# A change to a kernel

A Trainium2 kernel in raw Bass. Each change is traced through the code before it is run; then its result is given, and at the end why.

## The inputs

From the reference program:

~~~python
kernel_name = 'mk_conv_preact_d2_conv_nchw256_r4_3fde74'
~~~

The reference program's inputs, by name, type and shape:

~~~text
x: float32 [32, 64, 56, 56]
L0_conv_w1: float32 [32, 32, 3, 3]
L0_conv_w2: float32 [32, 32, 3, 3]
L0_conv_g1: float32 [32]
L0_conv_b1: float32 [32]
L0_conv_g2: float32 [64]
L0_conv_b2: float32 [64]
L0_conv_g3: float32 [32]
L0_conv_b3: float32 [32]
L1_conv_dw_w: float32 [64, 1, 3, 3]
L1_conv_dw_b: float32 [64]
L1_conv_om_w: float32 [216, 64]
L1_conv_om_b: float32 [216]
L1_conv_vp_w: float32 [64, 64]
L1_conv_vp_b: float32 [64]
L1_conv_op_w: float32 [64, 64]
~~~

## The kernel

This version passes the check below. Parts that the changes do not touch are left out, as marked.

~~~python
from contextlib import ExitStack
import numpy as np
import concourse.bass as bass
from concourse import mybir
f32 = mybir.dt.float32
i32 = mybir.dt.int32
bf16 = mybir.dt.bfloat16
ALU = mybir.AluOpType
ACT = mybir.ActivationFunctionType
AX = mybir.AxisListType
H = W = 56
HW = H * W
C = 64
CO = 32
S = 2
HH = H // 2
HALF = HH * W
TAPS = 9
PARTS = 3
CR = 7
NCH = HH // CR
CN = CR * W
PW = W + 2
NXB = 3
EPS = 1e-5
# ... lines 26 to 31 left out
BR = 4
NT = H // BR
TN = BR * W
# ... lines 35 to 50 left out
TP = 2 * W
TILES = HW // TP
VP = W + 5
W3 = OMC + 3 * C + TAPS + 1
G1, B1, G2A, G2B, B2A, B2B, G3, B3 = range(8)
def wait(eng, sem, value):
    if not isinstance(value, int) or value > 0:
        eng.wait_ge(sem, value)
def l0_passes(nc, x, w1t, w2t, par, con, l1_d, l2_d, x3_d, ab3, pairs):
    ctx = ExitStack()
    with ctx:
        def sb(name, shape, dt=f32):
            return ctx.enter_context(nc.sbuf_tensor(name, shape, dt))
        def sem(name):
            return ctx.enter_context(nc.semaphore(name))
        wf = sb("wf", [128, TAPS, S * CO])
        wr = sb("wr", [128, TAPS, S * CO])
        wb = sb("wb", [128, 2, PARTS, TAPS, S * CO], bf16)
        prm = sb("prm", [128, 8])
        avg = sb("avg", [128, 3, 128])
# ... lines 71 to 77 stand in the diff
        mv = sb("mv", [128, 2, 2])
        rhs = sb("rhs", [128, 2, 2])
        gs = sb("gs", [128, 2, 4, 2])
        eps = sb("eps", [128, 2])
        spare = sb("spare", [128, 1])
        half = sb("half", [128, 2])
# ... lines 84 to 87 left out
        st_l = sb("st_l", [128, pairs, NCH, BN_F])
        sc = sb("sc", [128, 40])
        vv = sb("vv", [128, 8, pairs])
        aff = sb("aff", [128, pairs, 4])
        af = sb("af", [128, 2, 4])
# ... lines 93 to 99 stand in the diff
            for h in range(2):
                for s in range(S):
                    at = 64 * h + CO * s
                    eng.dma_start(
                        xt[at:at + CO, buf(p), :, :].rearrange("p a t f -> p (a t) f"),
                        x[S * p + s, :, h * HALF:(h + 1) * HALF].rearrange("(g t c) f -> c g t f", g=2, t=2),
                    ).then_inc(done, 16)
        def x_of(p, t):
            return xt[:, buf(p), t, :].rearrange("p a f -> p (a f)")
        def rows(ap):
# ... lines 110 to 120 stand in the diff
                    for h in range(2):
                        r = HH * h + CR * c + k // 3
                        mm = pe.matmul(cv[c][64 * h:64 * h + 64, 0:CN], wb[:, layer, j, k, :],
                                       cin[:, u, r:r + CR, k % 3:k % 3 + W],
                                       start=(k == 0 and j == 0), stop=(k == TAPS - 1 and j == PARTS - 1))
            mm.then_inc(done, 1)
# ... lines 127 to 140 stand in the diff
                sp.dma_start(prm[:, :], par).then_inc(par_in, 16)
                sp.dma_start(avg[:, :, :], con).then_inc(par_in, 16)
                sp.wait_ge(w_zero, 1)
                for t in range(2):
# ... lines 145 to 150 stand in the diff
                        for q in range(2):
                            at = 64 * t + CO * s + 16 * q
# ... lines 153 to 213 stand in the diff
            def _(dve):
                def channel_stats(p, i, u):
                    dve.wait_ge(x_in[u], NX * i + NX)
                    for t in range(2):
                        for c in range(NCH):
                            b = dve.bn_stats(bx[:, t, c, :], x_of(p, t)[:, CN * c:CN * (c + 1)])
                    b.then_inc(bx_ok, 1)
                    dve.wait_ge(bx_ok, p + 1)
# ... lines 222 to 224 left out
                    b.then_inc(mv_ok, 1)
                    dve.wait_ge(mv_ok, p + 1)
                    dve.tensor_copy(rhs[:, :, 0], mv[:, :, 0])
                    dve.tensor_tensor(rhs[:, :, 1], mv[:, :, 0], mv[:, :, 0], ALU.mult).then_inc(sq_ok, 1)
                    dve.wait_ge(sq_ok, p + 1)
                    dve.tensor_tensor(rhs[:, :, 1], rhs[:, :, 1], mv[:, :, 1], ALU.add).then_inc(rhs_ok, 1)
                def group_stats(p, u):
                    gp = ps[:, 0:4].rearrange("p (t k) -> p t k", t=2)
                    dve.wait_ge(grp_ok, p + 1)
                    dve.tensor_copy(st_c[:, bass.ts(p, 1), :, :].rearrange("p a t k -> p (a t) k"), rhs[:, :, :])
                    dve.tensor_copy(gs[:, u, 0, :], gp[:, :, 0])
                    dve.tensor_scalar(gs[:, u, 3, :], gp[:, :, 0], -1.0, None, ALU.mult).then_inc(neg_ok, 1)
                    dve.wait_ge(neg_ok, p + 1)
                    dve.tensor_tensor(gs[:, u, 1, :], gs[:, u, 0, :], gs[:, u, 3, :], ALU.mult).then_inc(m2_ok, 1)
                    dve.wait_ge(m2_ok, p + 1)
                    dve.tensor_tensor(gs[:, u, 1, :], gs[:, u, 1, :], gp[:, :, 1], ALU.add).then_inc(var_ok, 1)
                def leaky(p, u):
                    dve.wait_ge(evac_ok, NCH * (p + 1))
                    dve.scalar_tensor_tensor(out=lt[:, u, :], in0=lt[:, u, :], scalar=SLOPE, in1=lt[:, u, :],
                                             op0=ALU.mult, op1=ALU.max).then_inc(leaky_ok, 1)
                def moments(p, u):
                    dve.wait_ge(leaky_ok, p + 1)
                    for c in range(NCH):
                        dve.bn_stats(st_l[:, bass.ts(p, 1), c, :].rearrange("p a f -> p (a f)"),
                                     lt[:, u, CN * c:CN * (c + 1)])
                    dve.scalar_tensor_tensor(out=junk[:, :], in0=x_of(p, 0), scalar=gs[:, u, 0, 0:1],
                                             in1=lt[:, u, :], op0=ALU.subtract, op1=ALU.mult,
                                             accum_out=cross[:, u:u + 1]).then_inc(cross_ok, 1)
                    dve.wait_ge(rstd_ok, p + 1)
                    dve.tensor_copy(st_g[:, bass.ts(p, 1), :, :].rearrange("p a k t -> p (a k) t"), gs[:, u, :, :])
                    dve.wait_ge(cross_ok, p + 1)
                    dve.tensor_copy(st_x[:, bass.ts(p, 1)], cross[:, u:u + 1]).then_inc(used_ok, 1)
                    dve.wait_ge(used_ok, p + 1)
                def step(p, i, u, last):
                    if not last:
                        channel_stats(p + 1, i + u, 1 - u)
                        group_stats(p + 1, 1 - u)
                    leaky(p, u)
# ... lines 263 to 268 stand in the diff
                step(pairs - 2, pairs // 2 - 1, 0, False)
                step(pairs - 1, pairs // 2 - 1, 1, True)
            @block.gpsimd
            def _(pool):
                def rstd(p, u):
                    pool.wait_ge(var_ok, p + 1)
                    pool.tensor_tensor(gs[:, u, 2, :], gs[:, u, 1, :], eps[:, :], ALU.add).then_inc(eps_ok, 1)
                    pool.wait_ge(eps_ok, p + 1)
                    pool.tensor_tensor(gs[:, u, 2, :], gs[:, u, 2, :], half[:, :], ALU.pow).then_inc(rstd_ok, 1)
                with pool.Fori(0, pairs // 2) as i:
                    for u in range(2):
                        rstd(2 * i + u, u)
            @block.scalar
# ... lines 282 to 292 stand in the diff
                    for c in range(NCH):
                        if c == 2 and not last:
                            signs(p + 1, i + u, 1 - u)
                        evacuate(act, u, c, conv_ok, NCH * p + c + 1, evac_ok)
                signs(0, 0, 0)
                with act.Fori(0, pairs // 2 - 1) as i:
                    for u in range(2):
                        step(2 * i + u, i, u, False)
                step(pairs - 2, pairs // 2 - 1, 0, False)
                step(pairs - 1, pairs // 2 - 1, 1, True)
            @block.tensor
            def _(pe):
                def groups(p):
                    pe.wait_ge(rhs_ok, p + 1)
# ... lines 307 to 313 stand in the diff
                        wait(pe, evac_ok, NCH * (p - 1) + c + 1)
                        conv_chunk(pe, 0, u, c, conv_ok)
                groups(0)
                step(0, 0, 0, False)
# ... lines 318 to 323 left out
        fold, avg_ok, bvar_ok, beps_ok, brstd_ok = map(sem, ("fold", "avg_ok", "bvar_ok", "beps_ok", "brstd_ok"))
# ... lines 325 to 327 left out
        with nc.Block() as block:
            @block.vector
            def _(dve):
                then = steps(dve, fold)
# ... lines 332 to 342 left out
                for t, mean, square in ((0, MA, EA), (1, MB, EB)):
                    cm, ce = st_c[:, :, t, 0], st_c[:, :, t, 1]
                    gm, gr = st_g[:, :, 0, t], st_g[:, :, 2, t]
                    tt(vv[:, 0, :], cm, gm, ALU.subtract)
# ... lines 347 to 362 left out
                for out, a, b, e in ((V1, ML, ML, EL), (COV, ML, MA, ELA), (V2A, MA, MA, EA), (V2B, MB, MB, EB)):
                    tt(c(T0), m(a), m(b), ALU.mult)
                    tt(c(out), m(e), c(T0), ALU.subtract)
# ... lines 366 to 381 left out
                tt(c(KA), q(B2A), c(T0), ALU.subtract)
                tt(c(T0), m(MB), c(SCB), ALU.mult)
                tt(c(KB), q(B2B), c(T0), ALU.subtract)
# ... lines 385 to 390 left out
            def _(pe):
                pe.wait_ge(fold, 4 + 2 * 12 + 3)
                pe.matmul(ps[:, 0:7], avg[:, 1, :], sc[:, 0:7], start=True, stop=True).then_inc(avg_ok, 1)
            @block.gpsimd
            def _(pool):
                def rstd(out, var):
                    pool.tensor_scalar(sc[:, out:out + 1], sc[:, var:var + 1], EPS, None, ALU.add).then_inc(beps_ok, 1)
                    n[0] += 1
                    pool.wait_ge(beps_ok, n[0])
                    pool.tensor_tensor(sc[:, out:out + 1], sc[:, out:out + 1], half[:, 0:1], ALU.pow).then_inc(brstd_ok, 1)
                n = [0]
                pool.wait_ge(bvar_ok, 1)
                rstd(R1, V1)
# ... lines 404 to 412 stand in the diff
            "af_ok", "ta_ok", "x3a_ok", "x3b_ok", "sign2_ok", "conv2_ok", "evac2_ok", "leaky2_ok", "stat2_ok"))
        NL = 2 * 16
        with nc.Block() as block:
            @block.sync
            def _(sp):
# ... lines 418 to 426 stand in the diff
                            sp.dma_start(
                                x3_d[S * p + s, :, h * HALF:(h + 1) * HALF].rearrange("(o t) f -> o t f", t=2),
# ... lines 429 to 458 stand in the diff
                    sp.wait_ge(x3_out[u], NX * (pairs // 2))
                    sp.wait_ge(l2_out[u], NL * (pairs // 2))
            @block.vector
            def _(dve):
# ... lines 463 to 468 stand in the diff
                                             in1=lin[:, u, :], op0=ALU.mult, op1=ALU.add).then_inc(x3a_ok, 1)
                def leaky(p, i, u):
                    dve.wait_ge(evac2_ok, NCH * (p + 1))
                    dve.scalar_tensor_tensor(out=lt[:, u, :], in0=lt[:, u, :], scalar=SLOPE, in1=lt[:, u, :],
                                             op0=ALU.mult, op1=ALU.max).then_inc(leaky2_ok, 1)
                    dve.wait_ge(leaky2_ok, p + 1)
                    for c in range(NCH):
                        b = dve.bn_stats(st_l[:, bass.ts(p, 1), c, :].rearrange("p a f -> p (a f)"),
                                         lt[:, u, CN * c:CN * (c + 1)])
                    b.then_inc(stat2_ok, 1)
                    dve.wait_ge(stat2_ok, p + 1)
                def step(p, i, u, last):
                    if not last:
                        x3a(p + 1, i + u, 1 - u)
                    leaky(p, i, u)
# ... lines 484 to 490 left out
            def _(act):
                def x3_and_signs(p, i, u):
                    act.wait_ge(l1_in[u], 16 * i + 16)
                    act.wait_ge(af_ok, p + 1)
                    act.activation(lin[:, u, :], lin[:, u, :], ACT.Identity, scale=sc[:, ALPHA:ALPHA + 1],
                                   bias=af[:, u, 1:2]).then_inc(ta_ok, 1)
                    settle(act)
                    act.wait_ge(x_in2[u], NX * i + NX)
                    act.activation(x_of(p, 1), x_of(p, 1), ACT.Identity, scale=af[:, u, 2:3],
# ... lines 500 to 511 stand in the diff
                        if c == 1 and not last:
                            x3_and_signs(p + 1, i + u, 1 - u)
                        evacuate(act, u, c, conv2_ok, NCH * p + c + 1, evac2_ok)
                x3_and_signs(0, 0, 0)
                with act.Fori(0, pairs // 2 - 1) as i:
                    for u in range(2):
                        step(2 * i + u, i, u, False)
                step(pairs - 2, pairs // 2 - 1, 0, False)
                step(pairs - 1, pairs // 2 - 1, 1, True)
# ... lines 521 to 527 stand in the diff
                step(0, 0, 0)
                step(1, 0, 1)
                with pe.Fori(1, pairs // 2) as i:
                    for u in range(2):
                        step(2 * i + u, i, u)
        fold3, avg3_ok, var3_ok, eps3_ok, rstd3_ok = map(sem, ("fold3", "avg3_ok", "var3_ok", "eps3_ok", "rstd3_ok"))
        M3, E3, V3, R3, A3, K3 = range(6)
        with nc.Block() as block:
            @block.vector
            def _(dve):
                then = steps(dve, fold3)
# ... lines 539 to 546 left out
                dve.tensor_tensor(c(V3), c(E3), c(V3), ALU.subtract).then_inc(var3_ok, 1)
# ... lines 548 to 550 left out
                then(dve.tensor_tensor(c(K3), prm[:, B3:B3 + 1], c(K3), ALU.subtract))
# ... lines 552 to 554 left out
            def _(pe):
                pe.wait_ge(fold3, 4)
                pe.matmul(ps[:, 0:2], avg[:, 1, :], sc[:, M3:E3 + 1], start=True, stop=True).then_inc(avg3_ok, 1)
                pe.wait_ge(fold3, 9)
                pe.matmul(ps[:, 0:2], avg[:, 2, :], sc[:, A3:K3 + 1], start=True, stop=True).then_inc(avg3_ok, 1)
            @block.gpsimd
            def _(pool):
                pool.wait_ge(var3_ok, 1)
                pool.tensor_scalar(sc[:, R3:R3 + 1], sc[:, V3:V3 + 1], EPS, None, ALU.add).then_inc(eps3_ok, 1)
                pool.wait_ge(eps3_ok, 1)
                pool.tensor_tensor(sc[:, R3:R3 + 1], sc[:, R3:R3 + 1], half[:, 0:1], ALU.pow).then_inc(rstd3_ok, 1)
def l1_pass(nc, x, x3_d, l2_d, ab3, flag, con3, wts3, omb, vpb, w_d, v_d, out, pairs):
    ctx = ExitStack()
    with ctx:
        def sb(name, shape, dt=f32):
            return ctx.enter_context(nc.sbuf_tensor(name, shape, dt))
        def sem(name):
            return ctx.enter_context(nc.semaphore(name))
# ... lines 573 to 583 left out
        xp = sb("xp", [128, PW * PW + 8])
# ... lines 585 to 599 left out
        eps = sb("eps3", [128, 2])
# ... lines 601 to 609 left out
        image = xp[:, 0:PW * PW].rearrange("p (r w) -> p r w", w=PW)
# ... lines 611 to 614 left out
        con_in, cleared3, band_clear, shifts, lines_in = map(sem, ("con3_in", "cleared3", "band_clear", "shifts", "lines_in"))
        with nc.Block() as block:
            @block.sync
            def _(sp):
                sp.dma_start(cst[:, :, :], con3).then_inc(con_in, 16)
                sp.dma_start(wts[:, :], wts3).then_inc(con_in, 16)
                sp.dma_start(ombt[:, :], omb).then_inc(con_in, 16)
                for k in range(2):
                    sp.dma_start(vbt[:, k, :], vpb).then_inc(con_in, 16)
                sp.wait_ge(band_clear, 1)
                for u in range(2):
                    sp.dma_start(w_d[u, :].rearrange("(l z) -> l z", z=LINE), abuf[:, u, 0, 0:LINE]).then_inc(lines_in, 16)
                sp.wait_ge(con_in, 5 * 16)
                sp.wait_ge(lines_in, 2 * 16)
            @block.vector
            def _(dve):
                dve.memset(abuf[:, :, :, :], 0.0).then_inc(band_clear, 1)
                dve.memset(smat[:, :, :], 0.0).then_inc(shifts, 1)
                dve.wait_ge(con_in, 5 * 16)
                dve.wait_ge(shifts, 1)
                for e in range(CT):
                    c = 2 - e
                    lo, hi = max(0, c), min(W, W + c)
                    for s in range(S):
                        ins = dve.tensor_copy(smat[:, e, XL * s + lo:XL * s + hi], cst[:, 1, XL * s + lo - c:XL * s + hi - c])
                ins.then_inc(shifts, 1)
                dve.wait_ge(shifts, 2)
            @block.gpsimd
            def _(pool):
                pool.memset(xp[:, :], 0.0)
                pool.memset(omin[:, :, :, :], 0.0)
                pool.memset(vbd[:, :, :, :, :, :, :], 0.0)
                pool.memset(l2h[:, :, :], 0.0)
                pool.memset(eps[:, 0:1], EPS)
                pool.memset(eps[:, 1:2], -0.5)
                pool.memset(minus1[:, :], -1.0)
                pool.memset(far[:, :], 0.0).then_inc(cleared3, 1)
                pool.wait_ge(cleared3, 1)
        xl_in = [sem("xl_in0"), sem("xl_in1")]
        b3_ok, y_ok, bn3_ok, mv3_ok, sq3_ok, rh3_ok, neg3_ok, sq4_ok, vr3_ok, ep3_ok, rs3_ok, nb3_ok, xp_ok = map(sem, (
            "b3_ok", "y_ok", "bn3_ok", "mv3_ok", "sq3_ok", "rh3_ok", "neg3_ok", "sq4_ok", "vr3_ok", "ep3_ok", "rs3_ok",
            "nb3_ok", "xp_ok"))
        tap_ok, dw1_ok, dw2_ok, dw3_ok, dw_ok = map(sem, ("tap_ok", "dw1_ok", "dw2_ok", "dw3_ok", "dw_ok"))
        om_ready, om_ok, abs_ok, hat_ok, mh_ok, pr_ok, mg1_ok, mg_ok = map(sem, (
            "om_ready", "om_ok", "abs_ok", "hat_ok", "mh_ok", "pr_ok", "mg1_ok", "mg_ok"))
        win_ok, wst_ok, amat_ok, accs_ok, misc_ready, misc_ok, carried, passed = map(sem, (
            "win_ok", "wst_ok", "amat_ok", "accs_ok", "misc_ready", "misc_ok", "carried", "passed"))
        act_passed = sem("act_passed")
        rows_ok = sem("rows_ok")
        w_out, a_in, v_out = ([sem(f"{n}{u}") for u in range(2)] for n in ("w_out", "a_in", "v_out"))
        vb_in = [sem(f"vb_in{u}") for u in range(VSLOT)]
        out_ok = [sem(f"out_ok{k}") for k in range(PIECES)]
# ... lines 667 to 670 left out
        NORM_ROWS = H // 4
        STORE_AT = {6: (0, 0), 9: (0, 1), 13: (0, 2), 2: (1, 3)}
        def near(i, j, n, first, last):
            if (last and j + n >= NT) or (first and j + n < 0):
# ... lines 675 to 678 left out
        def norm_needed(j):
            return min(H - 1, BR * (j + 1)) // NORM_ROWS
        def phase(i, j):
            return NT * i + j + 5
        with nc.Block() as block:
            @block.sync
            def _(sp):
                def load_piece(q, k):
                    at = slice(PIECE * k, PIECE * (k + 1))
                    wait(sp, y_ok, 2 * (PIECES * q + k - 1))
                    sp.sem_inc(passed)
                    wait(sp, out_ok[k], 16 * (q - 1))
# ... lines 691 to 698 left out
                def store_piece(q, k):
                    at = slice(PIECE * k, PIECE * (k + 1))
# ... lines 701 to 704 left out
                def read_weights(i, j):
# ... lines 706 to 708 left out
                    wait(sp, amat_ok, NT * i + j - 1)
                    lines = w_d[u, :]
                    for b in range(W // 8):
# ... lines 712 to 715 left out
                def write_values(i, j):
# ... lines 717 to 719 left out
                    wait(sp, vb_in[(j - 2) % VSLOT], 4 * 16 * (2 * i + (j - 2) // VSLOT + 1))
                    sp.dma_start(v_d[u, :].rearrange("(l z) -> l z", l=LANES), vsb[:, u, :, :, :].rearrange("l g c z -> l (g c z)")).then_inc(v_out[u], 16)
                def read_values(i, j):
# ... lines 723 to 725 left out
                    wait(sp, amat_ok, NT * i + j - VSLOT + 2)
                    rows = v_d[u, :]
                    for g in range(GS):
                        src = bass.AP(rows.tensor, rows.offset + BR * 2 * G * g, [[BR * C, 32], [32 * BR * C, 2 * S], [1, BR * 2 * G]])
                        to = vbd[g:g + 125:4, :, :, j % VSLOT, g, :, :].rearrange("p s b c z -> p (s b) (c z)")
                        sp.dma_start(to, src).then_inc(vb_in[j % VSLOT], 16)
                def step(i, j, first, last):
                    n = near(i, j, 2, first, last)
                    if n:
                        read_values(*n)
                    n = near(i, j, 3, first, last)
                    if n:
                        write_values(*n)
                    read_weights(i, j)
                    if j in STORE_AT:
                        back, k = STORE_AT[j]
                        if not (first and back):
                            store_piece(i - back, k)
                    if j in LOAD_AT:
                        ahead, k = LOAD_AT[j]
                        if i + ahead < pairs:
                            load_piece(i + ahead, k)
# ... lines 748 to 762 left out
            def _(dve):
                def sum_half(q, h):
                    k, at = h // 2, slice(BNP * h, BNP * (h + 1))
                    part = slice(BNP * (h % 2), BNP * (h % 2 + 1))
# ... lines 767 to 792 left out
                def copy_values(i, j):
                    u = j % 2
                    wait(dve, v_out[u], 16 * turn(i, j))
# ... lines 796 to 809 left out
                def mask_hats(i, j):
                    wait(dve, pr_ok, 3 * (NT * i + j))
# ... lines 812 to 815 left out
                def products(i, j):
                    t = NT * i + j
                    wait(dve, win_ok, t - 1)
                    dve.wait_ge(mh_ok, t + 1)
                    for a, slots in ((1, slice(1, 4)), (0, slice(0, 11, 5)), (2, slice(8, 3, -2))):
# ... lines 821 to 836 left out
                def step(i, j, first, last):
                    n = near(i, j, 2, first, last)
                    if n:
                        copy_om(*n)
                    n = near(i, j, 1, first, last)
                    if n:
                        mask_hats(*n)
                        products(*n)
                    if not last:
                        if j < HALVES:
                            sum_half(i + 1, j)
                        if j == STATS_AT:
                            channel_stats(i + 1)
                    read_misc(phase(i, j), i + 1 if j == GROUPS_AT and not last else None,
                              near(i, j, 4, first, last), near(i, j, -2, first, last))
# ... lines 852 to 871 left out
            def _(pool):
                def deviation(q):
                    pool.wait_ge(vr3_ok, q + 1)
                    wait(pool, xp_ok, 4 * q)
                    pool.tensor_tensor(g3[:, 2:3], g3[:, 1:2], eps[:, 0:1], ALU.add).then_inc(ep3_ok, 1)
                    pool.wait_ge(ep3_ok, q + 1)
                    pool.tensor_tensor(g3[:, 2:3], g3[:, 2:3], eps[:, 1:2], ALU.pow).then_inc(rs3_ok, 1)
                    pool.wait_ge(rs3_ok, q + 1)
                    pool.tensor_tensor(g3[:, 3:4], g3[:, 0:1], g3[:, 2:3], ALU.mult).then_inc(nb3_ok, 1)
                def depthwise(i, j):
# ... lines 882 to 888 left out
                    wait(pool, om_ready, n - 1)
                    pool.wait_ge(dw3_ok, n + 1)
                    pool.tensor_tensor(omin[:, j % 2, :, 0:W], d[:, 0, :].rearrange("p (r w) -> p r w", w=W),
                                       d[:, 8, :].rearrange("p (r w) -> p r w", w=W), ALU.add).then_inc(dw_ok, 1)
                def merge(i, j):
                    t = NT * i + j
                    rows = lambda at: pr[:, j % 2, at, :, :, :].rearrange("p k e x z -> p k (e x z)")
                    pool.wait_ge(pr_ok, 3 * t + 2)
                    pool.tensor_tensor(rows(slice(1, 3)), rows(slice(1, 3)), rows(slice(5, 11, 5)), ALU.add).then_inc(mg1_ok, 1)
                    pool.wait_ge(pr_ok, 3 * t + 3)
                    pool.wait_ge(mg1_ok, t + 1)
                    pool.tensor_tensor(rows(slice(2, 4)), rows(slice(2, 4)), rows(slice(8, 5, -2)), ALU.add).then_inc(mg_ok, 1)
                def step(i, j, first, last):
                    n = near(i, j, 1, first, last)
                    if n:
                        merge(*n)
                    n = near(i, j, 4, first, last)
                    if n:
                        depthwise(*n)
                    if not last and j == GROUPS_AT:
                        deviation(i + 1)
# ... lines 910 to 921 left out
            def _(act):
                def normalise(q, m):
                    act.wait_ge(nb3_ok, q + 1)
                    rows = slice(NORM_ROWS * m, NORM_ROWS * (m + 1))
                    act.activation(image[:, 1 + NORM_ROWS * m:1 + NORM_ROWS * (m + 1), 1:1 + W],
                                   y[:, bass.ts(q % 2, 1), :].rearrange("p a (r w) -> p (a r) w", w=W)[:, rows, :],
                                   ACT.Identity, scale=g3[:, 2:3], bias=g3[:, 3:4]).then_inc(xp_ok, 1)
                def taps(i, j):
# ... lines 930 to 932 left out
                    wait(act, dw_ok, NT * i + j - 1)
                    act.wait_ge(xp_ok, 4 * i + norm_needed(j) + 1)
                    for k in range(TAPS):
                        r = BR * j + k // 3
                        ins = act.activation(dwt[:, j % 2, k, :].rearrange("p (r w) -> p r w", w=W),
                                             image[:, r:r + BR, k % 3:k % 3 + W],
                                             ACT.Identity, scale=dww[:, k:k + 1], bias=dwb if k == TAPS - 1 else 0.0)
                    ins.then_inc(tap_ok, 1)
                def hats(i, j):
                    t, u = NT * i + j, j % 2
                    off = oms[:, u, 0:2 * TAPS, :]
                    wait(act, pr_ok, 3 * (t - 1))
# ... lines 945 to 948 left out
                    act.activation(hj[:, :, :], ht[:, u, 1, :, :], ACT.Relu, bias=minus1[:, :], accum_out=far[:, bass.ts(t, 1)])
                    act.activation(ht[:, u, 1, :, :], ht[:, u, 1, :, :], ACT.Identity, scale=-1.0, bias=1.0)
                    act.activation(ht[:, u, 0, :, :], off, ACT.Relu, scale=-1.0).then_inc(hat_ok, 1)
                def copy_weights(i, j):
                    u = j % 2
                    wait(act, w_out[u], 16 * turn(i, j))
# ... lines 955 to 961 left out
                def write_weights(i, j):
# ... lines 963 to 965 left out
                    wait(act, a_in[u], 7 * 16 * turn(i, j))
                    lines = w_d[u, :].rearrange("(l z) -> l z", z=LINE)[:, 0:GS * SEEN].rearrange("l (g q) -> l g q", q=SEEN)
                    act.dma_start(lines[:, :, 0:BAND], wst[:, u, :, :]).then_inc(w_out[u], 16)
                def copy_acc(i, j):
                    t = NT * i + j
                    wait(act, misc_ready, t + 6)
                    act.wait_ge(amat_ok, t + 1)
                    act.activation(accs[:, j % 2, :], acc_p[:, 0:TN], ACT.Copy).then_inc(accs_ok, 1)
                def step(i, j, first, last):
                    n = near(i, j, 2, first, last)
                    if n:
                        hats(*n)
                    n = near(i, j, -2, first, last)
                    if n:
                        copy_acc(*n)
                    copy_weights(i, j)
                    write_weights(i, j)
                    n = near(i, j, 5, first, last)
                    if n:
                        taps(*n)
# ... lines 986 to 999 left out
            def _(pe):
# ... lines 1001 to 1020 left out
                def offsets_and_misc(p, group=None, value=None, output=None, offset=None):
                    wait(pe, misc_ok, p)
                    if value:
                        pe.wait_ge(xp_ok, 4 * value[0] + norm_needed(value[1]) + 1)
                    if offset:
                        t = NT * offset[0] + offset[1]
                        pe.wait_ge(dw_ok, t + 1)
                        wait(pe, om_ok, t)
# ... lines 1029 to 1047 left out
                def offsets(i, j):
                    t = NT * i + j
                    pe.wait_ge(dw_ok, t + 1)
                    wait(pe, om_ok, t)
# ... lines 1052 to 1056 left out
                def windows(i, j):
                    t = NT * i + j
                    wait(pe, wst_ok, t)
# ... lines 1060 to 1068 left out
                def apply(i, j):
# ... lines 1070 to 1073 left out
                    wait(pe, accs_ok, NT * i + j)
                    rows = range(max(0, y0 - 2), min(H, y0 + BR + 2))
# ... lines 1076 to 1090 left out
                def step(i, j, first, last):
                    n = near(i, j, -2, first, last)
                    if n:
                        apply(*n)
                    windows(i, j)
                    offsets_and_misc(phase(i, j), i + 1 if j == GROUPS_AT and not last else None,
                                     near(i, j, 4, first, last), near(i, j, -2, first, last), near(i, j, 3, first, last))
# ... lines 1098 to 1109 left out
def flag_far(nc, far, flag, total_p):
    with ExitStack() as ctx:
        total = ctx.enter_context(nc.sbuf_tensor("far_total", [LANES, 2], f32))
        summed, joined, flagged = (ctx.enter_context(nc.semaphore(n)) for n in ("far_summed", "far_joined", "far_flagged"))
        with nc.Block() as block:
            @block.vector
            def _(dve):
                dve.memset(total[:, 1:2], 1.0)
                dve.tensor_reduce(total[:, 0:1], far[:, :], AX.X, ALU.add).then_inc(summed, 1)
                dve.wait_ge(joined, 1)
                dve.tensor_scalar(flag[0:1, 0:1], total_p[0:1, 0:1], 0.0, None, ALU.is_gt).then_inc(flagged, 1)
                dve.wait_ge(flagged, 1)
            @block.tensor
            def _(pe):
                pe.wait_ge(summed, 1)
                pe.matmul(total_p[0:1, 0:1], total[:, 0:1], total[:, 1:2], start=True, stop=True).then_inc(joined, 1)
def general_pass(nc, x, x3_d, l2_d, ab3, flag, con3, wts3, omb, vpb, places, vpad, out, samples):
    with ExitStack() as ctx:
        def sb(name, shape, dt=f32):
            return ctx.enter_context(nc.sbuf_tensor(name, shape, dt))
        def sem(name):
            return ctx.enter_context(nc.semaphore(name))
# ... lines 1132 to 1146 left out
        eps = sb("g_eps", [C, 2])
# ... lines 1148 to 1172 left out
        con_in, zeroed, ready, padded = map(sem, ("g_con_in", "g_zeroed", "g_ready", "g_padded"))
        in_ok, x1_ok, bn_ok, rh_ok, st_ok, var_ok, dev_ok, out_ok = map(sem, (
            "g_in", "g_x1", "g_bn", "g_rh", "g_st", "g_var", "g_dev", "g_out"))
        pool_ok, pre_ok, tile_ok, carrier = map(sem, ("g_pool", "g_pre", "g_tile", "g_carrier"))
        vst_ok, v_ready, vs_ok, v_in = map(sem, ("g_vst", "g_v_ready", "g_vs_ok", "g_v_in"))
        ost_ok, om_ready, idx_ok, got_in, got_ok, acc_ok, t_ready, t_ok, o_ready, y_ok = map(sem, (
            "g_ost", "g_om_ready", "g_idx", "g_got_in", "g_got_ok", "g_acc_ok", "g_t_ready", "g_t_ok", "g_o_ready", "g_y"))
        def chain(eng, done, start):
            n = [0]
            def then(ins):
                n[0] += 1
                ins.then_inc(done, 1)
                eng.wait_ge(done, start + n[0])
            return then, n
        with nc.Block() as block:
            @block.sync
            def _(sp):
                for to, fr in ((cst[:, :, :], con3), (wts[:, :], wts3), (ombt[:, :], omb[0:TP, :]),
                               (vbt[:, :], vpb[0:TP, :])):
                    sp.dma_start(to, fr).then_inc(con_in, 16)
                sp.dma_start(plc[:, :, :], places).then_inc(out_ok, 16)
                sp.wait_ge(zeroed, 1)
                for g in range(G):
                    sp.dma_start(vpad[g * VP * VP:(g + 1) * VP * VP, :].rearrange("(r w) c -> r (w c)", r=VP),
                                 zero[:, :]).then_inc(padded, 16)
                sp.wait_ge(con_in, 4 * 16)
                sp.wait_ge(out_ok, 16)
                sp.wait_ge(padded, G * 16)
            @block.vector
            def _(dve):
                dve.memset(zero[:, :], 0.0).then_inc(zeroed, 1)
                dve.memset(l2s[:, :], 0.0)
                dve.memset(xp[:, :, :], 0.0)
                dve.memset(eps[:, 0:1], EPS)
                dve.memset(eps[:, 1:2], -0.5).then_inc(ready, 1)
                dve.wait_ge(ready, 1)
        PRE = 2 + 4 + 3 + TAPS
        TILE = 15
        with nc.Block() as block:
            @block.sync
            def _(sp):
                far = sp.value_load(flag[0:1, 0:1], min_val=0, max_val=1)
                with sp.If(far > 0):
                    with sp.Fori(0, samples) as n:
# ... lines 1217 to 1222 left out
                        with sp.Fori(0, TILES) as t:
                            sp.wait_ge(vs_ok, TILES * n + t + 1)
                            for r in range(2):
                                sp.dma_start(
                                    vpad.rearrange("(g r w) c -> r w g c", g=G, r=VP)[bass.ds(2 * t + r + 2, 1), 2:2 + W, :, :].rearrange("a w g c -> (a w) g c"),
                                    vs[W * r:W * (r + 1), :].rearrange("p (g c) -> p g c", g=G)).then_inc(v_in, 16)
# ... lines 1229 to 1233 left out
            def _(dve):
                def x1_and_norm(n):
# ... lines 1236 to 1252 left out
                    dve.tensor_tensor(gst[:, 1:2], gst[:, 1:2], st_p[0:C, 1:2], ALU.add).then_inc(var_ok, 1)
# ... lines 1254 to 1321 left out
            def _(pool):
                far = pool.value_load(flag[0:1, 0:1], min_val=0, max_val=1)
                with pool.If(far > 0):
                    with pool.Fori(0, samples) as n:
                        then, used = chain(pool, pool_ok, 2 * n)
                        pool.wait_ge(var_ok, n + 1)
# ... lines 1328 to 1344 left out
            def _(pe):
# ... lines 1346 to 1362 left out
def program(nc, x, w1t, w2t, par, con, con3, wts3, omb, vpb, places, out):
    samples = x.shape[0]
    pairs = samples // S
    l1_d = nc.dram_tensor("l1_scratch", [pairs, 128, HALF], f32).ap()
# ... lines 1367 to 1369 left out
    v_d = nc.dram_tensor("rows_scratch", [2, LANES * BR * C], f32).ap()
# ... lines 1371 to 1383 left out
    for col, v in ((G1, L0_conv_g1), (B1, L0_conv_b1), (G2A, L0_conv_g2[:CO]), (G2B, L0_conv_g2[CO:]),
                   (B2A, L0_conv_b2[:CO]), (B2B, L0_conv_b2[CO:]), (G3, L0_conv_g3), (B3, L0_conv_b3)):
# ... lines 1386 to 1428 left out
~~~

## The check

Each version is built for the chip and then run in the instruction-level simulator with its race detector on. The run must end, and the outputs must be finite and agree with the reference within bounds. A version can fail by a data race, a semaphore race, a deadlock, NaN or inf, wrong values, a read of memory that it has not written, or a refusal by the build. The simulator fills memory that was never written with NaN and refuses most reads of bytes that still belong to an earlier tile.

## Change 1, to the kernel above

~~~diff
--- before.py
+++ after.py
@@ -71,7 +71,6 @@
         xt = sb("xt", [128, NXB, 2, HALF])
         lt = sb("lt", [128, 2, HALF])
         lin = sb("lin", [128, 2, HALF])
-        sg = sb("sg", [128, 2, 2, HH, PW], bf16)
         cin = sb("cin", [128, 2, H + 2, PW], bf16)
         junk = sb("junk", [128, HALF])
         bx = sb("bx", [128, 2, NCH, BN_F])
@@ -93,7 +92,6 @@
         cv = [ctx.enter_context(nc.psum_tensor(f"cv{c}", [128, 512], f32)) for c in range(NCH)]
         ps = ctx.enter_context(nc.psum_tensor("ps", [128, 512], f32))
         NX = 4 * 16
-        NS = 4 * 16
         def buf(p):
             return bass.ts(p % NXB, 1)
         def load_x(eng, p, done):
@@ -110,11 +108,21 @@
             return ap.rearrange("p (r w) -> p r w", w=W)
         def settle(eng):
             eng.wait_ge(par_in, 32)
-        def move_signs(eng, u, done):
-            for t in range(2):
-                for h in range(2):
-                    eng.dma_start(cin[64 * t:64 * t + 64, u, 1 + HH * h:1 + HH * (h + 1), :],
-                                  sg[64 * h:64 * h + 64, u, t, :, :]).then_inc(done, 16)
+        def write_signs(act, p, u, t, bias):
+            for h in range(2):
+                lanes = slice(64 * h, 64 * h + 64)
+                a = act.activation(cin[64 * t:64 * t + 64, u, 1 + HH * h:1 + HH * (h + 1), 1:1 + W],
+                                   rows(xt[lanes, buf(p), t, :].rearrange("p a f -> p (a f)")),
+                                   ACT.Sign, bias=gs[lanes, u, 3, t:t + 1] if bias else 0.0)
+            return a
+        def split_weights(dve, layer, loads, start):
+            then = steps(dve, w_split, start)
+            dve.wait_ge(w_in, 16 * loads)
+            then(dve.tensor_copy(wb[:, layer, 0], wf[:, :, :]))
+            then(dve.tensor_tensor(wr[:, :, :], wf[:, :, :], wb[:, layer, 0], ALU.subtract))
+            then(dve.tensor_copy(wb[:, layer, 1], wr[:, :, :]))
+            then(dve.tensor_tensor(wr[:, :, :], wr[:, :, :], wb[:, layer, 1], ALU.subtract))
+            then(dve.tensor_copy(wb[:, layer, 2], wr[:, :, :]))
         def conv_chunk(pe, layer, u, c, done):
             for k in range(TAPS):
                 for j in range(PARTS):
@@ -127,14 +135,15 @@
         def evacuate(act, u, c, conv, conv_at, done):
             act.wait_ge(conv, conv_at)
             act.activation(lt[:, u, CN * c:CN * (c + 1)], cv[c][:, 0:CN], ACT.Copy).then_inc(done, 1)
-        def steps(eng, done):
-            n = [0]
+        def steps(eng, done, start=0):
+            n = [start]
             def then(ins):
                 n[0] += 1
                 ins.then_inc(done, 1)
                 eng.wait_ge(done, n[0])
             return then
         par_in, w_in, w_zero, w_split, cleared = map(sem, ("par_in", "w_in", "w_zero", "w_split", "cleared"))
+        x_in = [sem("x_in0"), sem("x_in1")]
         with nc.Block() as block:
             @block.sync
             def _(sp):
@@ -145,6 +154,34 @@
                     for s in range(S):
                         at, oc = 64 * t + CO * s, CO * s + 16 * t
                         sp.dma_start(wf[at:at + CO, :, oc:oc + 16], w1t[:, :, 16 * t:16 * t + 16]).then_inc(w_in, 16)
+                load_x(sp, 0, x_in[0])
+                load_x(sp, 1, x_in[1])
+                sp.wait_ge(par_in, 32)
+            @block.gpsimd
+            def _(pool):
+                for col in (0, PW - 1):
+                    pool.memset(cin[:, :, 1:1 + H, col:col + 1], 0.0)
+                for row in (0, H + 1):
+                    pool.memset(cin[:, :, row, :], 0.0)
+                pool.memset(eps[:, :], EPS)
+                pool.memset(half[:, :], -0.5).then_inc(cleared, 1)
+                pool.wait_ge(cleared, 1)
+            @block.vector
+            def _(dve):
+                dve.memset(wf[:, :, :], 0.0).then_inc(w_zero, 1)
+                split_weights(dve, 0, 4, 0)
+        x_in2 = [sem("x_again0"), sem("x_again1")]
+        l1_in = [sem("l1_in0"), sem("l1_in1")]
+        l1_out = [sem("l1_out0"), sem("l1_out1")]
+        bx_ok, mv_ok, sq_ok, rhs_ok, grp_ok, neg_ok, m2_ok, var_ok, eps_ok, rstd_ok, sign_ok = map(sem, (
+            "bx_ok", "mv_ok", "sq_ok", "rhs_ok", "grp_ok", "neg_ok", "m2_ok", "var_ok", "eps_ok", "rstd_ok", "sign_ok"))
+        conv_ok, evac_ok, leaky_ok, cross_ok, used_ok = map(sem, ("conv_ok", "evac_ok", "leaky_ok", "cross_ok", "used_ok"))
+        with nc.Block() as block:
+            @block.sync
+            def _(sp):
+                def step(p, u):
+                    sp.wait_ge(leaky_ok, p + 1)
+                    sp.dma_start(l1_d[p, :, :], lt[:, u, :]).then_inc(l1_out[u], 16)
                 sp.wait_ge(w_zero, 2)
                 for t in range(2):
                     for s in range(S):
@@ -153,61 +190,27 @@
                             oc = CO * s + 16 * q
                             sp.dma_start(wf[at:at + 16, :, oc:oc + 16],
                                          w2t[t, :, :, 16 * q:16 * q + 16]).then_inc(w_in, 16)
-                sp.wait_ge(par_in, 32)
-            @block.gpsimd
-            def _(pool):
-                for col in (0, PW - 1):
-                    pool.memset(sg[:, :, :, :, col:col + 1], 0.0)
-                for row in (0, H + 1):
-                    pool.memset(cin[:, :, row, :], 0.0)
-                pool.memset(eps[:, :], EPS)
-                pool.memset(half[:, :], -0.5).then_inc(cleared, 1)
-                pool.wait_ge(cleared, 1)
-            @block.vector
-            def _(dve):
-                then = steps(dve, w_split)
-                for layer, loads in ((0, 4), (1, 12)):
-                    dve.memset(wf[:, :, :], 0.0).then_inc(w_zero, 1)
-                    dve.wait_ge(w_in, 16 * loads)
-                    then(dve.tensor_copy(wb[:, layer, 0], wf[:, :, :]))
-                    then(dve.tensor_tensor(wr[:, :, :], wf[:, :, :], wb[:, layer, 0], ALU.subtract))
-                    then(dve.tensor_copy(wb[:, layer, 1], wr[:, :, :]))
-                    then(dve.tensor_tensor(wr[:, :, :], wr[:, :, :], wb[:, layer, 1], ALU.subtract))
-                    then(dve.tensor_copy(wb[:, layer, 2], wr[:, :, :]))
-        x_in = [sem("x_in0"), sem("x_in1")]
-        signs_in = [sem("signs_in0"), sem("signs_in1")]
-        l1_out = [sem("l1_out0"), sem("l1_out1")]
-        bx_ok, mv_ok, sq_ok, rhs_ok, grp_ok, neg_ok, m2_ok, var_ok, eps_ok, rstd_ok, sign_ok = map(sem, (
-            "bx_ok", "mv_ok", "sq_ok", "rhs_ok", "grp_ok", "neg_ok", "m2_ok", "var_ok", "eps_ok", "rstd_ok", "sign_ok"))
-        conv_ok, evac_ok, leaky_ok, cross_ok, used_ok = map(sem, ("conv_ok", "evac_ok", "leaky_ok", "cross_ok", "used_ok"))
-        with nc.Block() as block:
-            @block.sync
-            def _(sp):
-                def signs(p, u):
-                    sp.wait_ge(sign_ok, p + 1)
-                    move_signs(sp, u, signs_in[u])
-                def step(p, u, last):
-                    if not last:
-                        signs(p + 1, 1 - u)
-                    sp.wait_ge(leaky_ok, p + 1)
-                    sp.dma_start(l1_d[p, :, :], lt[:, u, :]).then_inc(l1_out[u], 16)
-                load_x(sp, 0, x_in[0])
-                load_x(sp, 1, x_in[1])
                 sp.wait_ge(x_in[0], NX)
                 load_x(sp, 2, x_in[0])
-                signs(0, 0)
                 with sp.Fori(0, pairs // 2 - 2) as i:
                     for u in range(2):
-                        step(2 * i + u, u, False)
+                        step(2 * i + u, u)
                         settle(sp)
                         sp.wait_ge(used_ok, 2 * i + u + 1)
                         load_x(sp, 2 * i + u + 3, x_in[1 - u])
-                step(pairs - 4, 0, False)
+                step(pairs - 4, 0)
                 sp.wait_ge(used_ok, pairs - 3)
                 load_x(sp, pairs - 1, x_in[1])
-                step(pairs - 3, 1, False)
-                step(pairs - 2, 0, False)
-                step(pairs - 1, 1, True)
+                for u in range(2):
+                    sp.wait_ge(l1_out[u], 16)
+                    sp.dma_start(lin[:, u, :], l1_d[u, :, :]).then_inc(l1_in[u], 16)
+                step(pairs - 3, 1)
+                sp.wait_ge(used_ok, pairs - 2)
+                load_x(sp, 1, x_in2[1])
+                step(pairs - 2, 0)
+                step(pairs - 1, 1)
+                sp.wait_ge(used_ok, pairs)
+                load_x(sp, 0, x_in2[0])
                 for u in range(2):
                     sp.wait_ge(l1_out[u], 16 * (pairs // 2))
             @block.vector
@@ -263,6 +266,8 @@
                     moments(p, u)
                 channel_stats(0, 0, 0)
                 group_stats(0, 0)
+                dve.memset(wf[:, :, :], 0.0).then_inc(w_zero, 1)
+                split_weights(dve, 1, 12, 5)
                 with dve.Fori(0, pairs // 2 - 1) as i:
                     for u in range(2):
                         step(2 * i + u, i, u, False)
@@ -282,11 +287,8 @@
             def _(act):
                 def signs(p, i, u):
                     act.wait_ge(neg_ok, p + 1)
-                    wait(act, signs_in[u], NS * i)
                     for t in range(2):
-                        a = act.activation(sg[:, u, t, :, 1:1 + W],
-                                           rows(x_of(p, t)),
-                                           ACT.Sign, bias=gs[:, u, 3, t:t + 1])
+                        a = write_signs(act, p, u, t, True)
                     a.then_inc(sign_ok, 1)
                 def step(p, i, u, last):
                     wait(act, l1_out[u], 16 * i)
@@ -307,7 +309,7 @@
                     wait(pe, var_ok, p)
                     pe.matmul(ps[:, 0:4], avg[:, 0, :], rhs[:, :, :], start=True, stop=True).then_inc(grp_ok, 1)
                 def step(p, i, u, last):
-                    pe.wait_ge(signs_in[u], NS * i + NS)
+                    pe.wait_ge(sign_ok, p + 1)
                     for c in range(NCH):
                         if c == 2 and not last:
                             groups(p + 1)
@@ -404,9 +406,6 @@
                 rstd(R2B, V2B)
                 pool.wait_ge(bvar_ok, 2)
                 rstd(R2A, V2A)
-        x_in2 = [sem("x_again0"), sem("x_again1")]
-        l1_in = [sem("l1_in0"), sem("l1_in1")]
-        signs2 = [sem("signs2_in0"), sem("signs2_in1")]
         x3_out = [sem("x3_out0"), sem("x3_out1")]
         l2_out = [sem("l2_out0"), sem("l2_out1")]
         af_ok, ta_ok, x3a_ok, x3b_ok, sign2_ok, conv2_ok, evac2_ok, leaky2_ok, stat2_ok = map(sem, (
@@ -418,9 +417,8 @@
                 def load_l1(p, u):
                     wait(sp, x3a_ok, p - 1)
                     sp.dma_start(lin[:, u, :], l1_d[p, :, :]).then_inc(l1_in[u], 16)
-                def x3_and_signs(p, u):
+                def store_x3(p, u):
                     sp.wait_ge(sign2_ok, p + 1)
-                    move_signs(sp, u, signs2[u])
                     for h in range(2):
                         for s in range(S):
                             at = 64 * h + CO * s
@@ -429,30 +427,27 @@
                                 xt[at:at + CO, buf(p), :, :].rearrange("p a t f -> p (a t) f")).then_inc(x3_out[u], 16)
                 def step(p, u, last):
                     if not last:
-                        x3_and_signs(p + 1, 1 - u)
+                        store_x3(p + 1, 1 - u)
                     sp.wait_ge(leaky2_ok, p + 1)
                     for h in range(2):
                         sp.dma_start(l2_d[bass.ts(p, 1), :, h * HALF:(h + 1) * HALF].rearrange("a q f -> (a q) f"),
                                      lt[64 * h:64 * h + 64, u, :]).then_inc(l2_out[u], 16)
-                for p in range(2):
-                    load_x(sp, p, x_in2[p])
-                    load_l1(p, p)
                 sp.wait_ge(x_in2[0], NX)
                 load_x(sp, 2, x_in2[0])
-                x3_and_signs(0, 0)
+                store_x3(0, 0)
                 with sp.Fori(0, pairs // 2 - 2) as i:
                     for u in range(2):
-                        step(2 * i + u, u, False)
                         load_l1(2 * i + u + 2, u)
                         settle(sp)
                         sp.wait_ge(x3_out[u], NX * i + NX)
                         load_x(sp, 2 * i + u + 3, x_in2[1 - u])
-                step(pairs - 4, 0, False)
+                        step(2 * i + u, u, False)
                 load_l1(pairs - 2, 0)
                 sp.wait_ge(x3_out[0], NX * (pairs // 2 - 1))
                 load_x(sp, pairs - 1, x_in2[1])
+                step(pairs - 4, 0, False)
+                load_l1(pairs - 1, 1)
                 step(pairs - 3, 1, False)
-                load_l1(pairs - 1, 1)
                 step(pairs - 2, 0, False)
                 step(pairs - 1, 1, True)
                 for u in range(2):
@@ -463,6 +458,7 @@
                 def x3a(p, i, u):
                     wait(dve, sign2_ok, p - 1)
                     dve.tensor_copy(af[:, u, :], aff[:, bass.ts(p, 1), :].rearrange("p a k -> p (a k)")).then_inc(af_ok, 1)
+                    dve.wait_ge(x_in2[u], NX * i + NX)
                     dve.wait_ge(af_ok, p + 1)
                     dve.wait_ge(ta_ok, p + 1)
                     dve.scalar_tensor_tensor(out=x_of(p, 0), in0=x_of(p, 0), scalar=af[:, u, 0:1],
@@ -500,12 +496,10 @@
                                    bias=af[:, u, 3:4]).then_inc(x3b_ok, 1)
                     settle(act)
                     act.wait_ge(x3b_ok, p + 1)
-                    wait(act, signs2[u], NS * i)
-                    act.activation(sg[:, u, 1, :, 1:1 + W], rows(x_of(p, 1)), ACT.Sign)
+                    write_signs(act, p, u, 1, False)
                     settle(act)
                     act.wait_ge(x3a_ok, p + 1)
-                    act.activation(sg[:, u, 0, :, 1:1 + W], rows(x_of(p, 0)),
-                                   ACT.Sign).then_inc(sign2_ok, 1)
+                    write_signs(act, p, u, 0, False).then_inc(sign2_ok, 1)
                 def step(p, i, u, last):
                     wait(act, l2_out[u], NL * i)
                     for c in range(NCH):
@@ -521,7 +515,7 @@
             @block.tensor
             def _(pe):
                 def step(p, i, u):
-                    pe.wait_ge(signs2[u], NS * i + NS)
+                    pe.wait_ge(sign2_ok, p + 1)
                     for c in range(NCH):
                         wait(pe, evac2_ok, NCH * (p - 1) + c + 1)
                         conv_chunk(pe, 1, u, c, conv2_ok)
~~~

### Trace

1. The hunks, in order.
   - `sg`, `NS` and `move_signs` are removed. `write_signs` makes ACT write `cin` directly, and `split_weights` takes over the weight split.
   - `steps` gains `start`, and `x_in` moves up a block.
   - Block 1 gets loads 0 and 1, `cin` border memsets and only the layer 0 split.
   - Block 2: the w2t loads move in on SP and the second split on DVE. SP loses its sign moves. At its end SP prefetches `lin` from `l1_d` and `xt` pairs 1 and 0, on `l1_in` and `x_in2`.
   - PE now waits `sign_ok` in place of `signs_in`, and ACT's wait on `signs_in` is gone.
   - Pass 2 drops `signs2`. SP's `load_l1`/`load_x` move ahead of `step`, DVE `x3a` gains a wait on `x_in2`, and PE waits on `sign2_ok`.

2. Operands of `write_signs`. Input is 64 partitions from 64h and output is 64 partitions from 64t, each stepping in dim 0 only. The bias `gs[lanes, ...]` starts with the input. Both starts are 0 or 64 and the SBUF output is bf16. The four calls (t, h) cover rows 1..28 and 29..56, columns 1..56, of both halves. Pool's memsets cover columns 0 and 57 and rows 0 and 57, so every byte that the matmuls read has a writer, and Pool's `cleared` wait ends them inside block 1.

3. Can signs of p+1 overwrite `cin[:, 1-u]` while PE still reads pair p-1 there? In pass 1 the write follows `evacuate` at c = 1, which waits `conv_ok` at 7p+2. In pass 2 it follows c = 0, at 7p+1. Either value means that all seven chunks of p-1 are done, since matmuls complete in program order. PE's read of new signs waits `sign_ok` or `sign2_ok` at p+1, raised by the last ACT write on an in-order queue.

4. Weights. Block 1: 4 loads, `w_in` = 64, five `then` steps, so `w_split` = 5. Block 2: DVE's memset makes `w_zero` 2, SP waits 2 and issues 2·2·2 = 8 loads, and `w_in` reaches 192 = 16·12. The start of 5 matches. `wb[:, 1]` is disjoint from the `wb[:, 0]` that PE reads. DVE needs load 0 before its memset, and load 0 was issued in block 1, so SP waiting on `w_zero` forms no cycle.

5. Pass 1 loads. Load 3 goes on `x_in[1]` after `used_ok` 1. DVE's `step(0)` runs `channel_stats(1)` first, which waits `x_in[1]` at 64, so load 1 is known complete before load 3 adds to its semaphore. Load 2 on `x_in[0]` follows SP's own `sp.wait_ge(x_in[0], NX)`. Each load here is issued after the previous one on its semaphore has landed.

6. The prefetch of `lin`. `l1_out[0]` at 16 is unambiguous: store 2 follows ACT's wait on `l1_out[0]` at 16. For u = 1, store 1 must already be issued, which holds when the Fori runs at least once (pairs ≥ 6). The value of `pairs` is not worked out here. Pass 1 has no printed reader of `lin`.

7. The prefetch of `xt`. `load_x(sp, 1, x_in2[1])` fills buffer 1 once pairs up to pairs-3 are used. Buffer 1 is free only if neither pairs-2 nor pairs-1 is 1 modulo 3, which means pairs ≡ 1 (mod 3), such as 16. The later load of 0 waits for all pairs. This stays undecided here; the choice of 1 before 0 fits such a count.

8. Pass 2 SP, first trip. Start: `sp.wait_ge(x_in2[0], NX)`, load 2 on `x_in2[0]`, `store_x3(0, 0)`. Then i = 0, u = 0: `load_l1(2, 0)` waits `x3a_ok` at 1; `wait_ge(x3_out[0], 64)`; `load_x(sp, 3, x_in2[1])`; only then `step(0, 0, False)`. Is load 1 known complete, with `x_in2[1]` = 64, before load 3 begins adding?
   - `x3_out[0]` at 64 rests on `sign2_ok` 1, which is ACT's and DVE's work on pair 0. They wait `x_in2[0]`, not `x_in2[1]`.
   - `x3a_ok` at 1 is also pair 0.
   - The first waits on `x_in2[1]` are ACT's in `x3_and_signs(1, ...)` and DVE's new one in `x3a(1, ...)`. SP waits on neither before issuing load 3.
   - `settle` waits `par_in` only. In pass 1, SP waits `x_in[]` and `l1_out` but never `x_in2[1]`.

   In the earlier order `step(0, 0)` came first; its sign move waited `sign2_ok` 2, which ACT raises after `x_in2[1]` at 64. That order is gone.

9. Trip u = 1: `load_x(4, x_in2[0])` follows `x3_out[1]` at 64, from `sign2_ok` 2, and `step(0, 0)`'s `leaky2_ok` 1, whose DVE order covers `x3a(1)` only. Load 2's completion is first awaited at `x_in2[0]` = 128 for pair 2. `store_x3(2)`, which would imply it, lies in `step(1, 1)`, after load 4. So loads 2 and 4 may both be in flight on `x_in2[0]`. A middle trip repeats this: load p+3 is issued while load p+1 on the same semaphore has no completed wait behind it. The final `load_x(sp, pairs - 1, x_in2[1])` is also ahead of `step(pairs - 4)`.

10. Could queue order repair it? The Trainium skill's DMA page says that completion is not FIFO per issuing engine, and that with two DMAs in flight on one semaphore a wait can pass before the earlier has landed, because the later one's early increments fill the count. Here ACT and DVE wait `x_in2[1]` at 64, with 64 increments from load 1 and 64 from load 3 that nothing separates. The new DVE wait uses the same semaphore, so it cannot separate them.

11. Remaining places. `load_l1(2, 0)` on `l1_in[0]` follows `x3a_ok` 1, which needs `ta_ok` and hence ACT's wait at 16, so `l1_in` is clean. Buffer reuse for load 3 (buffer 0) follows `x3_out[0]`. No cycle appears: `load_l1(3, 1)` needs `x3a_ok` 2, whose inputs are all issued already.

12. Weighing. The direct sign writes and the weight move close. The `pairs`-dependent prefetch places are left open. The moved `load_x` in pass 2 loses its ordering on every trip, whatever the timing: increments of two loads can meet one wait on `x_in2`. The race detector is expected to report a semaphore race there. A stale read would only be its consequence.

Verdict before the run: it fails with a semaphore race (chance of passing: 13 in 100).

### Result

The version passed the check. It also gave the right result on a Trainium2 chip.

## Why change 1 passed

A near version failed with a data race:

~~~text
RaceCondition: Single-core race (core 0)
READ(xt) without proper synchronization with prior op WRITE(xt) that updates x_again0 to 16, but this READ only waited on x_again0 >= 0. The prior op is SDMA packets on HWDGE queue of SP (qSPDynamicHW) engines 0,1,2,3,4,5,6,7,8,9,10,11,12,13,14,15 (#100 on engine 0).
Prior Instruction I-278 :  SP DMACopy wait:S[used_ok]>=16 out=[dt.float32@xt_set:[[9408, 32], [1568, 2], [1, 1568]]] in=[dt.float32@x_set:[[3136, 16], [50176, 4], [1, 1568]]] queue=qSPDynamicHW mode=Copy oob_is_err=True cce_op=AluOpType.bypass single_packet=False ant_dge_precooked=False  update:S[x_again0]+=16
[cut]
~~~

From that version to this one:

~~~diff
--- before.py
+++ after.py
@@ -459,4 +459,5 @@
                     wait(dve, sign2_ok, p - 1)
                     dve.tensor_copy(af[:, u, :], aff[:, bass.ts(p, 1), :].rearrange("p a k -> p (a k)")).then_inc(af_ok, 1)
+                    dve.wait_ge(x_in2[u], NX * i + NX)
                     dve.wait_ge(af_ok, p + 1)
                     dve.wait_ge(ta_ok, p + 1)
~~~

The riskiest place is pair 0 in pass 2. DVE's `x3a` updates `x_of(p, 0)` after `ta_ok`, but ACT raises `ta_ok` after waiting only `l1_in` and `af_ok`; its own wait on `x_in2` comes later.

Before the change, SP issued `load_x(sp, p, x_in2[p])` and then `load_l1(p, p)`, so `l1_in` also covered x. The prefetch now issues the `lin` loads first, so that cover is lost. `dve.wait_ge(x_in2[u], NX * i + NX)` restores it. Without that line the near version raced: a READ of `xt` had waited only `x_again0 >= 0`, against a load issued after `used_ok` reached 16. That load is pair 0's, the only one on `x_again0` behind that wait; the message as printed cuts off the reader, but the one line that repairs the race stands in `x3a`.

The shared `x_in2` semaphores hold through SP's queue. Load 0 follows load 1, and the Trainium skill's DMA page says that an engine's semaphore increment lands only after every earlier write from that engine. The message shows such a load on all 16 engines, so `sp.wait_ge(x_in2[0], NX)` also proves load 1 done before load 3. Later, `x3_out` at the count for pair p proves load p+1 done, because `store_x3(p)` was issued after it, before load p+3.

The trace in hindsight. Step 8 failed: "Is load 1 known complete ...?" was answered from direct waits on `x_in2[1]` alone. Steps 9, 10 and 12 repeat this: "nothing separates" the increments is false. Step 10 took from the DMA page that completion is not FIFO, but left out that its example is a later k = 1 DMA after a k = 16 one. Here the 32-partition loads and stores use 16 engines, and the strongly ordered increment carries completion backwards. For load 4, `x3_out[1]` at 64 comes from `store_x3(1, 1)`, issued after load 2. The removed order in pass 2, x before `lin` with no DVE wait on x, was printed evidence of the same reliance.

Step 10 dismissed the new DVE wait as no separator; no step asked what it protects. Step 7's open count is settled by `used_ok` 16: pairs is 16, so buffer 1 is free for load 1. Step 3 also miscounted: `NCH = HH // CR` is 28 // 7 = 4, so the waits are `conv_ok` at 4p+2 and 4p+1 and a pair has four chunks, not seven; its conclusion still holds.

To carry over. When DMA loads on one queue are reordered, check for each reader which later completion had covered them: a later DMA's full count covers an earlier one if it uses every engine the earlier one used. Count that cover before calling two loads on one semaphore a race.
